# A change to a kernel

A Trainium2 kernel in raw Bass. Each change is traced through the code before it is run; then its result is given, and at the end why.

## The inputs

From the reference program:

~~~python
kernel_name = 'mk_gnn_resnorm_d4_gnn_r32_080f7c'
~~~

The reference program's inputs, by name, type and shape:

~~~text
x: float32 [50000, 160]
src: int32 [50000]
dst: int32 [50000]
edge_attr_16: float32 [50000, 16]
edge_attr_3: float32 [50000, 3]
edge_attr_4: float32 [50000, 4]
edge_attr_64: float32 [50000, 64]
edge_attr_8: float32 [50000, 8]
node_vec1: float32 [50000, 1]
L0_gnn_ln1_w0: float32 [64]
L0_gnn_ln1_b0: float32 [64]
L0_gnn_ln1_w1: float32 [32]
L0_gnn_ln2_w0: float32 [64]
L0_gnn_ln2_b0: float32 [64]
L0_gnn_ln2_w1: float32 [32]
L0_gnn_msrc_ws: float32 [64, 64]
L0_gnn_msrc_wv: float32 [32, 32]
L0_gnn_mdst_ws: float32 [64, 64]
L0_gnn_mdst_bs: float32 [64]
L0_gnn_mdst_wv: float32 [32, 32]
L0_gnn_rw1: float32 [64, 64]
L0_gnn_rb1: float32 [64]
L0_gnn_rg1: float32 [64]
L0_gnn_rbe1: float32 [64]
L0_gnn_rw2: float32 [64, 64]
L0_gnn_rb2: float32 [64]
L0_gnn_rg2: float32 [64]
L0_gnn_rbe2: float32 [64]
L0_gnn_rw3: float32 [64, 224]
L0_gnn_roff: float32 [224]
L0_gnn_lin_ws: float32 [96, 128]
L0_gnn_lin_bs: float32 [128]
L0_gnn_lin_wv: float32 [128, 32]
L0_gnn_alpha_dot: float32 [8, 8]
L0_gnn_proj_ws: float32 [64, 64]
L0_gnn_proj_bs: float32 [64]
L0_gnn_proj_wv: float32 [32, 32]
L0_gnn_f1_ws: float32 [64, 192]
L0_gnn_f1_bs: float32 [192]
L0_gnn_f1_wv: float32 [32, 64]
L0_gnn_f2_ws: float32 [128, 64]
L0_gnn_f2_bs: float32 [64]
L0_gnn_f2_wv: float32 [64, 32]
L1_gnn_Wfc1: float32 [16, 64]
L1_gnn_Wfc2: float32 [64, 192]
L1_gnn_Wsc0: float32 [64, 64]
L1_gnn_Wsc1: float32 [32, 32]
L1_gnn_Wl1_0: float32 [64, 64]
L1_gnn_Wl1_1: float32 [32, 32]
L1_gnn_Wl2_s: float32 [96, 64]
L1_gnn_Wl2_v: float32 [96, 32]
L1_gnn_Wa: float32 [96, 1]
L2_gnn_sc_w0: float32 [64, 64]
L2_gnn_sc_w1: float32 [32, 32]
L2_gnn_lin1_w0: float32 [64, 64]
L2_gnn_lin1_w1: float32 [32, 32]
L2_gnn_fc_w1: float32 [8, 64]
L2_gnn_fc_w2: float32 [64, 192]
L2_gnn_lin2_w0: float32 [96, 64]
L2_gnn_lin2_w1: float32 [96, 32]
L2_gnn_lin3_w: float32 [96, 1]
L3_gnn_lin1_ws: float32 [64, 64]
L3_gnn_lin1_wv: float32 [32, 32]
L3_gnn_fc_w1: float32 [64, 64]
L3_gnn_fc_w2: float32 [64, 224]
L3_gnn_sc_ws: float32 [64, 96]
L3_gnn_sc_wv: float32 [32, 32]
L3_gnn_lin2_ws: float32 [96, 96]
L3_gnn_lin2_wv: float32 [128, 32]
~~~

## The kernel

This version passes the check below. Parts that the changes do not touch are left out, as marked.

~~~python
from contextlib import ExitStack
import numpy as np
import concourse.bass as bass
from concourse import mybir
F32 = mybir.dt.float32
I32 = mybir.dt.int32
ALU = mybir.AluOpType
ACT = mybir.ActivationFunctionType
AX_X = mybir.AxisListType.X
P = 128
CHUNK = 512
TILES = CHUNK // P
# ... lines 13 to 15 left out
XD = 4 * D
XW = XD + 8
# ... lines 18 to 69 left out
LAYERS = {1: (16, 0.25, 192, 2, 65), 2: (8, 1.0 / float(np.sqrt(8.0)), 192, 2, 65),
          3: (64, I8, 224, 3, 96)}
class Signal:
    def __init__(self, sem, unit=1, credit=2):
        self.sem, self.unit, self.count, self.credit = sem, unit, credit, credit
    def after(self, n):
        return (n + self.count) * self.unit
# ... lines 77 to 80 left out
        self.g, self.slot, self.quad, self.half, self.quarter = g, k % 2, k % 4, half, quarter
def pipeline(eng, chunks, stages):
    most = max(d for _, d in stages)
    lead = most + (-most) % 4
    rounds = (chunks - lead) // 4
    def static(t):
        for stage, d in stages:
            if 0 <= t - d < chunks:
                stage(Step(t - d, t - d, (t - d) // 2, (t - d) // 4))
    for t in range(lead):
        static(t)
    with eng.Fori(0, rounds) as i:
        for k in range(4):
            for stage, d in stages:
                c = lead + k - d
                stage(Step(i * 4 + c, c, i * 2 + c // 2, i + c // 4))
    for t in range(lead + 4 * rounds, chunks + most):
        static(t)
def ahead(g, k, chunks):
    return min(g + k, chunks) if type(g) is int else g + k
def gnn_kernel(nc, inp, out):
    chunks = inp["x"].shape[0]
# ... lines 103 to 120 left out
    with ctx:
        src_table, dst_table = dram("src_table", [nodes, D]), dram("dst_table", [nodes, D])
        x_rows = [inp["x"]] + [dram(f"x_rows_{k}", [chunks, P, XW]) for k in (1, 2, 3)]
# ... lines 124 to 129 left out
        tops_dram = dram("tops_dram", [HEADS, 2, nodes])
        unit_dram = dram("unit_dram", [P, tiles * 6])
        w_all = sb("w_all", [P, WCOLS])
        def W(name, rows=None, cols=None):
            r, c = SHAPES[name]
            r0, r1 = rows or (0, r)
            c0, c1 = cols or (0, c)
            return w_all[r0:r1, OFFSETS[name] + c0:OFFSETS[name] + c1]
        ident = W("ident")
        power = sb("power", [P, 3 * TILES])
        half_pi = sb("half_pi", [P, 1])
        join_mask = sb("join_mask", [P, TILES, tiles])
        idx = two("edge_idx", [P, 2 * TILES], I32)
        node_idx = two("node_idx", [P, TILES, SLOT], I32)
        where = two("where", [P, 4 * TILES + SLOT], I32)
        dst_row = two("dst_row", [P, TILES, P], I32)
        attr = four("attr", [P, TILES, 6])
        xin = four("xin", [P, XW])
        xt = sb("xt", [P, XD])
        scal_e = two("scal_e", [P, 2 * P])
        radial = two("radial", [P, TILES, 224])
        tmp = [sb(f"tmp_{k}", [P, TILES * 96]) for k in range(4)]
        work, y = two("work", [P, TILES, D]), two("y", [P, TILES, D])
        aux = two("aux", [P, TILES, AGG])
        gate = two("gate", [P, TILES, 96])
        stats = four("stats", [P, 96])
        fm, bm = two("fm", [HEADS, CHUNK]), two("bm", [HEADS, CHUNK])
        psum = ctx.enter_context(nc.psum_tensor("banks", [P, 8, 512], F32))
# ... lines 158 to 164 stand in the diff
            return ap.rearrange("p (i t c) -> p i t c", i=3, t=TILES)
        def tiled(k, cols):
            return psum[:, k:k + 2, :].rearrange("p b (t c) -> p (b t) c", t=2)[:, :, 0:cols]
        ready = signal("ready", 1, 1)
        attr_in, unit_in = slots("attr_in", 16), slots("unit_in", 16)
        all_vec_in, length_sb = signal("all_vec_in", 16, 0), signal("length_sb", 1, 0)
        idx_in = slots("idx_in", 16)
        scal_in, place_of_in = slots("scal_in", 16), slots("place_of_in", 32)
        ids_in = [signal(f"ids_in_{k}", 16, 2) for k in range(4)]
        edges_in = [signal(f"edges_in_{k}", 64, 0) for k in range(4)]
        rows_in, rows_b_in = slots("rows_in", 64, 0), slots("rows_b_in", 64, 0)
        pre_in, table_out, hid_in, vec_in = (slots("pre_in", 16), slots("table_out", 32),
                                             slots("hid_in", 16), slots("vec_in", 16))
        weights_in, placed = slots("weights_in", 64, 0), slots("placed", 64, 0)
        place_in = slots("place_in", 16)
        sums_out = slots("sums_out", 16)
        node_in, out_out, ets_out = slots("node_in", 16), slots("out_out", 16), slots("ets_out", 16)
        node_out = [signal(f"node_out_{k}", 16, 2) for k in range(4)]
        of_quad = [len(range(k, chunks, 4)) for k in range(4)]
        of_pair = [len(range(k, chunks // 2, 2)) for k in range(2)]
        soft_in = [signal(f"soft_in_{k}", 48, 2) for k in range(4)]
        cols_in = [signal(f"cols_in_{k}", 16, 2) for k in range(2)]
        soft_values = [signal(f"soft_values_{k}", 16, 2) for k in range(4)]
        pre_quad = [signal(f"pre_quad_{k}", 16, 2) for k in range(4)]
        values_quad = [signal(f"values_quad_{k}", 16, 2) for k in range(4)]
        tops_quad = [signal(f"tops_quad_{k}", 32, 2) for k in range(4)]
        xt_mm, xt_sb = signal("xt_mm"), signal("xt_sb")
        hid_mm, hid_sb = signal("hid_mm"), signal("hid_sb")
# ... lines 193 to 196 left out
        mid_step, pre_step, sum_step = signal("mid_step"), signal("pre_step"), signal("sum_step")
# ... lines 198 to 226 left out
            def after(self, n):
                return self.sig.after(self.first + n)
# ... lines 229 to 248 left out
        def messages(dve, chain, es, ev, w, attr6, to, with_scalar, crossed):
# ... lines 250 to 277 left out
            if crossed:
# ... lines 279 to 297 left out
        def edge_layer(layer):
            fan, radial_scale, w_cols, parts, v_at = LAYERS[layer]
            crossed = layer == 3
            table, scalars = e_rows[layer], inp[f"scal_e{layer}"]
            steps = 9 + 4 * crossed
            cols, row_steps = v_at + 96, 2
            PART = ((0, P), (1, P), (0, 96))
            with ExitStack() as own, nc.Block() as block:
                erow = [sb(f"erow_{layer}_{k}", [P, TILES, EROW + 65], own=own) for k in range(4)]
                mid = two(f"mid_{layer}", [P, TILES, 256 + 96 * crossed], own=own)
                mid_t, hid_p = sb(f"turned_{layer}", [P, parts, CHUNK], own=own), sb(f"hid_p_{layer}", [P, 2 * P], own=own)
# ... lines 309 to 313 left out
                def _(sp):
                    def load_ids(s):
                        precompute(sp, pre_step.after((s.g - 3) * 2))
                        sp.wait_ge(ready.sem, 1)
                        sp.wait_ge(pre_step.sem, pre_step.after((s.g - 3) * 2))
                        sp.dma_start(ids[s.quad][:], inp["edge_idx"][bass.ds(s.g, 1)].rearrange("o p t -> (o p) t")) \
                            .then_inc(ids_in[s.quad].sem, 16)
                    def load_edges(s):
                        precompute(sp, hid_mm.after(s.g - 1), pre_step.after((s.g - 1) * 2))
# ... lines 323 to 327 left out
                        sp.wait_ge(pre_step.sem, pre_step.after((s.g - 1) * 2))
# ... lines 329 to 334 left out
                    pipeline(sp, chunks, [(load_ids, 0), (load_edges, 1), (lambda s: store_sums(sp, s, s.g, layer, res), 6)])
# ... lines 336 to 338 left out
                def _(pool):
# ... lines 340 to 349 left out
                    pipeline(pool, chunks, [(gather, 0)])
                @block.tensor
                def _(pe):
                    def hidden(s):
                        precompute(pe, scal_in[s.slot].after(s.half + 1), hid_sb.after(s.g), part_sb.after(parts * (s.g - 3) + 2))
# ... lines 355 to 357 left out
                        pe.wait_ge(part_sb.sem, part_sb.after(parts * (s.g - 3) + 2))
                        pe.matmul(bank(1, P, 2 * P), W(f"fc1_{layer}"), scal_e[s.slot][:, :],
                                  start=True, stop=True).then_inc(hid_mm.sem, 1)
                    def turn_part(s, k):
                        b, n = PART[k]
                        if k == 0:
                            pe.wait_ge(mid_step.sem, mid_step.after((s.g + 1) * steps))
                            pe.wait_ge(part_sb.sem, part_sb.after(parts * s.g))
                        elif k == 1:
                            pe.wait_ge(hid_sb.sem, hid_sb.after(ahead(s.g, 3, chunks)))
                        else:
                            pe.wait_ge(part_sb.sem, part_sb.after(parts * s.g + 1))
                        for t in range(TILES):
                            last = pe.transpose(psum[0:n, b, t * P:(t + 1) * P],
                                                mid[s.slot][:, t, k * P:k * P + n], ident)
                        last.then_inc(part_mm.sem, 1)
                    def weights(s):
                        pe.wait_ge(hid_sb.sem, hid_sb.after(s.g + 1))
                        pe.wait_ge(w_sb.sem, w_sb.after(s.g))
                        for k in range(2):
                            for h in range(2):
                                last = pe.matmul(psum[:, 2 + h, k * w_cols:(k + 1) * w_cols],
                                                 hid_p[h * 64:(h + 1) * 64, k * P:(k + 1) * P],
                                                 W(f"fc2_{layer}", (h * 64, h * 64 + 64), (h * w_cols, h * w_cols + w_cols)),
                                                 start=True, stop=True)
                        last.then_inc(w_mm.sem, 1)
                    def sums(s):
                        precompute(pe, rows_step.after((s.g + 1) * row_steps), res_sb.after(s.g))
                        pe.wait_ge(ready.sem, 1)
                        pe.wait_ge(rows_step.sem, rows_step.after((s.g + 1) * row_steps))
                        pe.wait_ge(res_sb.sem, res_sb.after(s.g))
                        for t in range(TILES):
                            last = pe.matmul(tiled(6, cols)[:, t], segs[s.quad][:, t, :], rows[s.slot][:, t, 0:cols],
                                             start=True, stop=True)
                        last.then_inc(sums_mm.sem, 1)
                    def linear(s):
                        pe.wait_ge(part_sb.sem, part_sb.after(parts * (s.g + 1)))
                        pe.wait_ge(linear_sb.sem, linear_sb.after(s.g))
                        to = tiled(4, cols + C1)
                        for t in range(TILES):
                            cut = slice(t * P, (t + 1) * P)
                            if crossed:
                                pe.matmul(to[:, t, v_at:cols], mid_t[0:96, 2, cut], W("lc3"), start=True, stop=True)
                            pe.matmul(to[:, t, 0:v_at + C1], mid_t[:, 0, cut], W(f"la{layer}"),
                                      start=not crossed, stop=True, skip_group_check=crossed)
                            last = pe.matmul(to[:, t, v_at + C1:cols + C1], mid_t[:, 1, cut], W(f"lb{layer}"),
# ... lines 404 to 411 stand in the diff
                        act.wait_ge(hid_mm.sem, hid_mm.after(s.g + 1))
                        act.wait_ge(w_mm.sem, w_mm.after(s.g))
                        act.activation(hid_p[:, :], bank(1, P, 2 * P), ACT.Silu, scale=radial_scale) \
                            .then_inc(hid_sb.sem, 1)
                    def weights(s):
                        act.wait_ge(w_mm.sem, w_mm.after(s.g + 1))
                        act.wait_ge(mid_step.sem, mid_step.after((s.g - 1) * steps))
                        act.activation(radial[s.slot][:, :, 0:w_cols].rearrange("p (t b) c -> p b t c", b=2),
                                       psum[:, 2:4, 0:2 * w_cols].rearrange("p b (t c) -> p b t c", t=2), ACT.Copy) \
                            .then_inc(w_sb.sem, 1)
                    def wrap(s):
                        act.wait_ge(edges_in[s.quad].sem, edges_in[s.quad].after(s.quarter + 1))
                        act.activation(erow[s.quad][:, :, EROW:EROW + 64], erow[s.quad][:, :, 1 + C0:1 + C0 + 64],
                                       ACT.Copy).then_inc(wrap_sb.sem, 1)
                    def copy_part(s, k):
                        b, n = PART[k]
                        act.wait_ge(part_mm.sem, part_mm.after(parts * s.g + k + 1))
                        act.wait_ge(linear_mm.sem, linear_mm.after(s.g))
                        act.activation(mid_t[0:n, k, :], bank(b, n), ACT.Copy).then_inc(part_sb.sem, 1)
                    def linear(s):
                        act.wait_ge(linear_mm.sem, linear_mm.after(s.g + 1))
                        act.wait_ge(sums_mm.sem, sums_mm.after(s.g - 1))
                        act.activation(rows[s.slot][:], tiled(4, cols + C1), ACT.Copy).then_inc(linear_sb.sem, 1)
                    def sums(s):
                        act.wait_ge(sums_mm.sem, sums_mm.after(s.g + 1))
                        act.wait_ge(sums_out[s.slot].sem, sums_out[s.slot].after(s.half))
# ... lines 438 to 445 stand in the diff
                        chain = Chain(pre_step, s.g, 2)
                        dve.wait_ge(chain.sem, chain.after(0))
                        dve.wait_ge(place_of_in[s.slot].sem, place_of_in[s.slot].after(s.half + 1))
                        dve.wait_ge(ids_in[s.quad].sem, ids_in[s.quad].after(s.quarter + 1))
                        dve.wait_ge(sums_mm.sem, sums_mm.after(s.g - 3))
                        chain.did(dve.tensor_tensor(
                            segs[s.quad][:], dst_row[s.slot][:], spread(ids[s.quad][:, TILES:], 2, [P, TILES, P]),
                            ALU.is_equal).then_inc(chain.sem, 1))
                        dve.wait_ge(edges_in[s.quad].sem, edges_in[s.quad].after(s.quarter + 1))
                        chain.did(dve.tensor_tensor(
                            attr[s.quad][:], attr[s.quad][:],
                            erow[s.quad][:, :, 0:1].broadcast_to([P, TILES, 6]), ALU.mult).then_inc(chain.sem, 1))
                        chain.end()
                    def message(s):
                        chain = Chain(mid_step, s.g, steps)
                        dve.wait_ge(chain.sem, chain.after(0))
                        dve.wait_ge(pre_step.sem, pre_step.after((s.g + 1) * 2))
                        if crossed:
                            dve.wait_ge(wrap_sb.sem, wrap_sb.after(s.g + 1))
                        dve.wait_ge(w_sb.sem, w_sb.after(s.g + 1))
                        dve.wait_ge(part_mm.sem, part_mm.after(parts * (s.g - 1)))
                        m = mid[s.slot]
                        vec_to, cross_to = (m[:, :, a:b].rearrange("p t (i c) -> p t i c", i=3)
                                            for a, b in ((96, 192), (256, 352) if crossed else (0, 96)))
                        es, ev = erow[s.quad][:, :, 1:1 + C0], erow[s.quad][:, :, 1 + C0:EROW + 64 * crossed]
                        messages(dve, chain, es, ev.rearrange("p t (i c) -> p t i c", c=C1), radial[s.slot], attr[s.quad],
                                 (m, m[:, :, 192:256], vec_to, cross_to), True, crossed)
# ... lines 473 to 485 left out
                    pipeline(dve, chunks, [(message, 1), (spread_outer, 3), (prepare, 0)])
            for sig in (hid_mm, hid_sb, w_mm, w_sb, linear_mm, linear_sb, sums_mm, res_sb):
                sig.passed(chunks)
            if crossed:
# ... lines 490 to 495 left out
            for sig in (part_mm, part_sb):
                sig.passed(parts * chunks)
            rows_step.passed(row_steps * chunks)
            mid_step.passed(steps * chunks)
            pre_step.passed(2 * chunks)
# ... lines 501 to 518 left out
        def join(layer):
            cols, table = SUM_COLS[layer], seg_rows[layer]
            with ExitStack() as own, nc.Block() as block:
                join_h, join_t, join_o = (sb(f"join_{n}_{layer}", [P, TILES, cols], own=own)
                                          for n in ("heads", "tails", "sums"))
# ... lines 524 to 533 left out
                def _(pe):
                    pe.wait_ge(join_in.sem, join_in.after(2))
                    sums = tiled(0, cols)
                    for b in range(TILES):
                        of = join_mask[0:chunks].rearrange("p a (c t) -> p a t c", t=TILES)
                        for a in range(TILES):
                            last = pe.matmul(sums[0:chunks, b, :], of[:, a, b, :], join_t[0:chunks, a, :],
# ... lines 541 to 552 left out
        def load_nodes(sp, s, table, done, steps, pre_steps, turned=None):
            precompute(sp, done.after((s.g - 3) * steps), pre_step.after((s.g - 1) * pre_steps))
            sp.wait_ge(ready.sem, 1)
            sp.wait_ge(done.sem, done.after((s.g - 3) * steps))
            sp.wait_ge(pre_step.sem, pre_step.after((s.g - 1) * pre_steps))
# ... lines 558 to 573 left out
        def store_nodes(sp, s, table):
            precompute(sp, norm_sb.after(s.g + 1))
            sp.wait_ge(ready.sem, 1)
            sp.wait_ge(norm_sb.sem, norm_sb.after(s.g + 1))
            sp.dma_start(table[bass.ds(s.g, 1)].rearrange("o p c -> (o p) c"), xo[s.quad][:]) \
                .then_inc(node_out[s.quad].sem, 16)
        def store_e(sp, s, layer):
            precompute(sp, ets_sb.after(s.g + 1))
            sp.wait_ge(ready.sem, 1)
            sp.wait_ge(ets_sb.sem, ets_sb.after(s.g + 1))
            sp.dma_start(e_rows[layer][bass.ds(s.g * CHUNK, CHUNK), :].rearrange("(p t) c -> p t c", t=TILES),
                         ets[s.slot][:]).then_inc(ets_out[s.slot].sem, 16)
# ... lines 586 to 616 left out
        def final_norm(act, s):
            st = stats[s.quad]
            act.wait_ge(bias_sb.sem, bias_sb.after(s.g + 1))
            act.wait_ge(xt3_mm.sem, xt3_mm.after(s.g - 3))
            for t in range(TILES):
                for to, at, n in ((xo[s.quad][:, t * C0:(t + 1) * C0], 0, C0),
                                  (by_part(xo[s.quad][:, XS:XD])[:, :, t, :], C0, 3 * C1)):
                    of = yq[s.quad][:, t, at:at + n]
                    last = act.activation(to, of if at == 0 else of.rearrange("p (i c) -> p i c", i=3), ACT.Identity,
                                          bias=st[:, 40 + t:41 + t], scale=st[:, 36 + t:37 + t])
            last.then_inc(norm_sb.sem, 1)
        def turn_out(pe, s, to):
            precompute(pe, norm_sb.after(s.g + 1), xt3_sb.after(s.g))
            pe.wait_ge(ready.sem, 1)
            pe.wait_ge(norm_sb.sem, norm_sb.after(s.g + 1))
            pe.wait_ge(xt3_sb.sem, xt3_sb.after(s.g))
            turn(pe, to, xo[s.quad]).then_inc(xt3_mm.sem, 1)
        def mix_out(pe, s, layer, to):
            precompute(pe, xt3_sb.after(s.g + 1), ets_sb.after(s.g))
            pe.wait_ge(ready.sem, 1)
            pe.wait_ge(xt3_sb.sem, xt3_sb.after(s.g + 1))
            pe.wait_ge(ets_sb.sem, ets_sb.after(s.g))
            mix(pe, to, xt2, f"es{layer}", f"ev{layer}").then_inc(ets_mm.sem, 1)
        def copy_out(act, s, to):
            act.wait_ge(xt3_mm.sem, xt3_mm.after(s.g + 1))
            act.wait_ge(ets_mm.sem, ets_mm.after(s.g))
            act.activation(xt2[:, :], flat[:, to:to + XD], ACT.Copy).then_inc(xt3_sb.sem, 1)
        def rows_out(act, s, at):
            act.wait_ge(ets_mm.sem, ets_mm.after(s.g + 1))
            act.wait_ge(ets_out[s.slot].sem, ets_out[s.slot].after(s.half))
            act.activation(ets[s.slot][:, :, 0], xo[s.quad][:, XD:XD + TILES], ACT.Copy)
            act.activation(ets[s.slot][:, :, 1:1 + C0], by_tile(flat[:, at:at + XS]), ACT.Copy)
            act.activation(ets[s.slot][:, :, 1 + C0:].rearrange("p t (i c) -> p i t c", i=3),
                           by_part(flat[:, at + XS:at + XD]), ACT.Copy).then_inc(ets_sb.sem, 1)
        def node_layer(layer):
            table = x_rows[layer]
            sc_cols = 128 if layer < 3 else 192
            with_e = layer < 3
# ... lines 655 to 662 stand in the diff
                @block.sync
                def _(sp):
                    def store_out(s):
                        precompute(sp, norm_sb.after(s.g + 1))
                        sp.wait_ge(ready.sem, 1)
                        sp.wait_ge(norm_sb.sem, norm_sb.after(s.g + 1))
                        sp.dma_start(out[bass.ds(s.g * CHUNK, CHUNK), :].rearrange("(p t) c -> p t c", t=TILES),
# ... lines 670 to 679 stand in the diff
                        done = ets_out[k] if with_e else out_out[k]
                        sp.wait_ge(done.sem, done.after(chunks // 2))
                @block.tensor
                def _(pe):
                    def front(s):
                        precompute(pe, node_in[s.slot].after(s.half + 1), xt_sb.after(s.g))
                        pe.wait_ge(ready.sem, 1)
                        pe.wait_ge(node_in[s.slot].sem, node_in[s.slot].after(s.half + 1))
                        pe.wait_ge(xt_sb.sem, xt_sb.after(s.g))
# ... lines 689 to 701 stand in the diff
                    def front(s):
                        act.wait_ge(xt_mm.sem, xt_mm.after(s.g + 1))
                        act.wait_ge(sc_mm.sem, sc_mm.after(s.g))
                        act.activation(xt[:, :], flat[:, TURN:TURN + XD], ACT.Copy).then_inc(xt_sb.sem, 1)
                    def gates(s):
                        st = stats[s.quad]
                        act.wait_ge(pre_step.sem, pre_step.after((s.g + 1) * pre_steps))
                        act.wait_ge(sum_step.sem, sum_step.after((s.g - 1) * sum_steps))
                        if layer == 2:
                            act.activation(st[:, 60:64], st[:, 52:56], ACT.Sin)
                            act.activation(st[:, 64:68], st[:, 56:60], ACT.Sin, bias=half_pi[:, 0:1], scale=-1.0) \
                                .then_inc(gate_sb.sem, 1)
                        else:
                            act.activation(gate[s.slot][:, :, 0:64], aux[s.slot][:, :, 0:64], ACT.Silu)
                            act.activation(gate[s.slot][:, :, 64:96], aux[s.slot][:, :, 64:96], ACT.Tanh, scale=0.5) \
                                .then_inc(gate_sb.sem, 1)
                    def norm_out(s):
                        st = stats[s.quad]
                        act.wait_ge(bias_sb.sem, bias_sb.after(s.g + 1))
                        act.wait_ge(out_out[s.slot].sem, out_out[s.slot].after(s.half))
                        for t in range(TILES):
                            last = act.activation(work[s.slot][:, t, :], yq[s.quad][:, t, :], ACT.Identity,
                                                  bias=st[:, 40 + t:41 + t], scale=st[:, 36 + t:37 + t])
                        last.then_inc(norm_sb.sem, 1)
                    def roots(s):
                        st = stats[s.quad]
                        act.wait_ge(sum_step.sem, sum_step.after((s.g + 1) * sum_steps))
# ... lines 729 to 736 stand in the diff
                @block.gpsimd
                def _(pool):
                    pipeline(pool, chunks, [
                        (lambda s: gather_sums(pool, s, layer, sum_step, sum_steps), 0),
                        *[(lambda s: root(pool, s, 32, TILES, sum_step, sum_steps, root2_sb), 3)][:layer - 1]])
                @block.vector
                def _(dve):
                    def before(s):
                        chain = Chain(pre_step, s.g, pre_steps)
                        dve.wait_ge(chain.sem, chain.after(0))
                        st, sums, attrs = stats[s.quad], agg[s.quad], xin[s.quad][:, XD:XD + TILES]
                        dve.wait_ge(node_in[s.slot].sem, node_in[s.slot].after(s.half + 1))
                        dve.wait_ge(rows_in[s.slot].sem, rows_in[s.slot].after(s.half + 1))
                        dve.wait_ge(sum_step.sem, sum_step.after((s.g - 1) * sum_steps))
                        if layer == 1:
                            chain.did(dve.tensor_tensor(st[:, coef:coef + 4], sums[:, :, 0], xin[s.quad][:, XD + TILES:],
                                                        ALU.mult).then_inc(chain.sem, 1))
                        elif layer == 2:
                            angle, r, turns = st[:, 68:72], st[:, 52:56], st[:, 72:76]
                            two_pi = 2 * np.pi
                            p1 = float(np.float32(6.28125))
                            p2 = float(np.float32(np.floor((two_pi - p1) * 2 ** 22) / 2 ** 22))
                            p3 = float(np.float32(two_pi - p1 - p2))
                            nearest = 1.5 * 2.0 ** 23
                            k = chain.did(dve.scalar_tensor_tensor(angle, sums[:, :, 0], 0.1, attrs, ALU.mult, ALU.mult).then_inc(chain.sem, 1))
                            dve.wait_ge(chain.sem, chain.after(k))
                            k = chain.did(dve.tensor_scalar(turns, angle, 1 / two_pi, nearest, ALU.mult, ALU.add).then_inc(chain.sem, 1))
# ... lines 764 to 777 left out
                        else:
# ... lines 779 to 781 left out
                            chain.did(dve.tensor_tensor(z[:, :, 0:96], by_tile(flat[:, sc_s(s):sc_v(s)]), sums[:, :, 0:96],
                                                        ALU.add).then_inc(chain.sem, 1))
                            k = chain.did(dve.tensor_tensor(
                                *(ap[:, :, 96:].rearrange("p t (i c) -> p i t c", i=3) for ap in (z, sums)),
# ... lines 786 to 789 left out
                    def combine(s):
                        chain = Chain(sum_step, s.g, sum_steps)
                        dve.wait_ge(chain.sem, chain.after(0))
                        st, x, sums = stats[s.quad], xin[s.quad], agg[s.quad]
                        attrs, yy = x[:, XD:XD + TILES], yq[s.quad]
                        dve.wait_ge(pre_step.sem, pre_step.after((s.g + 1) * pre_steps))
                        dve.wait_ge(norm_sb.sem, norm_sb.after(s.g - 3))
                        if layer < 3:
# ... lines 798 to 817 left out
                            for t in range(TILES):
                                k = chain.did(dve.scalar_tensor_tensor(
                                    yy[:, t, :], sums[:, t, 1:D + 1], k2[:, t:t + 1], yy[:, t, :], ALU.mult, ALU.add).then_inc(chain.sem, 1))
# ... lines 821 to 833 left out
                        final_sums(dve, s, chain, x[:, XD:] if with_e else None)
# ... lines 835 to 841 left out
                    if layer == 1:
                        pipeline(dve, chunks, [(combine, 1), (over_root, 2), (before, 0)])
                    else:
                        pipeline(dve, chunks, [(lambda s: final_bias(dve, s), 3), (before, 0), (combine, 1)])
# ... lines 846 to 853 left out
            if with_e:
# ... lines 855 to 860 left out
            pre_step.passed(pre_steps * chunks)
            sum_step.passed(sum_steps * chunks)
        def node_pre():
            pre_steps, scale_steps = 2 * TILES + 4, 6
            with ExitStack() as own, nc.Block() as block:
# ... lines 866 to 869 left out
                def _(sp):
                    def load(s):
# ... lines 872 to 874 left out
                        sp.dma_start(xin[s.quad][:], x_rows[0][bass.ds(s.g, 1)].rearrange("o p c -> (o p) c")) \
# ... lines 876 to 883 left out
                    pipeline(sp, chunks, [(load, 0), (lambda s: load_place(sp, s), 0), (store, 5)])
# ... lines 885 to 887 left out
                def _(dve):
                    def statistics(s):
                        chain = Chain(pre_step, s.g, pre_steps)
# ... lines 891 to 926 left out
                    pipeline(dve, chunks, [(statistics, 0), (scale, 1)])
                @block.gpsimd
                def _(pool):
                    pipeline(pool, chunks, [(lambda s: place_rows(pool, s, (0, 1)), 0)])
# ... lines 931 to 933 left out
                def _(pe):
                    def front(s):
# ... lines 936 to 939 left out
                        turn(pe, TURN, normed[s.slot]).then_inc(xt_mm.sem, 1)
                    def back(s):
# ... lines 942 to 951 left out
                    pipeline(pe, chunks, [(front, 0), (back, 1)])
                @block.scalar
                def _(act):
                    def front(s):
                        act.wait_ge(xt_mm.sem, xt_mm.after(s.g + 1))
                        act.wait_ge(sc_mm.sem, sc_mm.after(s.g - 1))
                        act.activation(turned[s.slot][:, :], flat[:, TURN:TURN + XD], ACT.Copy).then_inc(xt_sb.sem, 1)
                    def back(s):
# ... lines 960 to 969 left out
                    def roots(s):
                        st = stats[s.quad]
                        act.wait_ge(pre_step.sem, pre_step.after((s.g + 1) * pre_steps))
                        act.activation(st[:, 40:48], st[:, 32:40], ACT.Sqrt).then_inc(root_sb.sem, 1)
                    pipeline(act, chunks, [(roots, 0), (front, 1), (back, 2)])
# ... lines 975 to 980 left out
            pre_step.passed(pre_steps * chunks)
            scale_step.passed(scale_steps * chunks)
        def edge_logits():
            steps, leaky_steps = 2 + 7 + 4, 5
            with ExitStack() as own, nc.Block() as block:
# ... lines 986 to 1000 left out
                def _(sp):
# ... lines 1002 to 1040 left out
                    pipeline(sp, chunks, [
# ... lines 1042 to 1048 left out
                def _(pool):
# ... lines 1050 to 1076 left out
                    pipeline(pool, chunks, [(gather, 3), (root_first, 0), (root, 2)])
                @block.tensor
                def _(pe):
# ... lines 1080 to 1128 left out
                    def weights(s, r):
# ... lines 1130 to 1153 left out
                    pipeline(pe, chunks, [
                        (lambda s: values(s, 0), 6), (r2, 3), (r1, 1), (h1, 0), (h2, 2), (lambda s: values(s, 1), 6),
                        (lambda s: variance(s, sq_1, 4, sq1_sb, v1_mm), 0), (lambda s: variance(s, sq_2, 5, sq2_sb, v2_mm), 2),
                        (messages_t, 5), (lambda s: weights(s, 0), 3), (logits, 8), (lambda s: weights(s, 1), 3)])
                @block.scalar
                def _(act):
# ... lines 1160 to 1198 left out
                    pipeline(act, chunks, [
# ... lines 1200 to 1209 left out
                def _(dve):
# ... lines 1211 to 1270 left out
                    def weights(s, r):
# ... lines 1272 to 1286 left out
                    pipeline(dve, chunks, [
                        (message, 4), (var1, 0), (var2, 2), (ln2, 3), (ln1, 1), (leaky, 7),
                        (lambda s: weights(s, 0), 3), (running_max, 8), (lambda s: weights(s, 1), 3)])
# ... lines 1290 to 1300 left out
        def edge_softmax():
            with ExitStack() as own, nc.Block() as block:
# ... lines 1303 to 1311 left out
                def _(sp):
                    def load(s):
                        c, edges = chunks - 1 - s.g, soft_in[s.quad]
                        precompute(sp, pre_step.after((s.g - 3) * 3), mid_step.after((s.g - 3) * 2))
                        sp.wait_ge(ready.sem, 1)
                        sp.wait_ge(pre_step.sem, pre_step.after((s.g - 3) * 3))
# ... lines 1318 to 1325 left out
                    def load_cols(s):
                        if s.quad % 2 == 0:
                            b = s.quad // 2
                            precompute(sp, pre_step.after((s.g - 2) * 3))
                            sp.wait_ge(ready.sem, 1)
                            sp.wait_ge(pre_step.sem, pre_step.after((s.g - 2) * 3))
                            sp.dma_start(cols[b][:], inp["dst_cols"][:, bass.ds((chunks - 2 - s.g) * TILES, 2 * TILES)]) \
                                .then_inc(cols_in[b].sem, 16)
                    pipeline(sp, chunks, [
# ... lines 1335 to 1339 left out
                def _(pool):
                    pipeline(pool, chunks, [(lambda s: place_rows(pool, s, (2, 3)), 0)])
# ... lines 1342 to 1344 left out
                def _(dve):
                    def maxima(s):
                        chain = Chain(pre_step, s.g, 3)
# ... lines 1348 to 1375 left out
                    pipeline(dve, chunks, [(maxima, 0), (weigh, 1)])
                @block.scalar
                def _(act):
                    def exponentials(s):
                        act.wait_ge(pre_step.sem, pre_step.after((s.g + 1) * 3))
# ... lines 1381 to 1388 left out
                    def sums(s):
# ... lines 1390 to 1393 left out
                    pipeline(act, chunks, [(exponentials, 0), (copy, 0), (sums, 2)])
                @block.tensor
                def _(pe):
# ... lines 1397 to 1405 left out
                    def sums(s):
# ... lines 1407 to 1412 left out
                    pipeline(pe, chunks, [(turn, 0), (sums, 1)])
            for sig in (xt_mm, xt_sb, sc_mm, gate_sb, res_sb):
                sig.passed(chunks)
            pre_step.passed(3 * chunks)
# ... lines 1417 to 1421 left out
        def node_first():
            den_steps, x1_steps, scale_steps, hidden_steps = 8, 2 * TILES + 8, 7, 2
            sum_steps = TILES + 2 * TILES + 1
# ... lines 1425 to 1427 left out
            with ExitStack() as own, nc.Block() as block:
# ... lines 1429 to 1435 left out
                def _(sp):
                    pipeline(sp, chunks, [
                        (lambda s: load_nodes(sp, s, x_rows[0], mid_step, x1_steps, den_steps), 0),
                        (lambda s: store_nodes(sp, s, x_rows[1]), 6), (lambda s: store_e(sp, s, 1), 7)])
# ... lines 1440 to 1444 left out
                def _(pe):
                    def turn_last(s):
# ... lines 1447 to 1449 left out
                        turn_out(pe, s, TURN)
                    def turn_norm(s):
# ... lines 1452 to 1455 left out
                        turn(pe, TURN, scaled[s.slot]).then_inc(xt2_mm.sem, 1)
                    def turn_sums(s):
                        precompute(pe, pre_step.after((s.g + 1) * den_steps), xt2_sb.after(s.g - 1))
                        pe.wait_ge(ready.sem, 1)
                        pe.wait_ge(pre_step.sem, pre_step.after((s.g + 1) * den_steps))
                        pe.wait_ge(xt2_sb.sem, xt2_sb.after(s.g - 1))
                        turn(pe, TURN, shares[s.slot]).then_inc(xt_mm.sem, 1)
                    def project(s):
                        read = sum_step.after((s.g - 2) * sum_steps - (sum_steps - TILES))
                        precompute(pe, ets_sb.after(s.g - 4), read)
                        pe.wait_ge(ready.sem, 1)
                        pe.wait_ge(xt_sb.sem, xt_sb.after(s.g + 1))
                        pe.wait_ge(sum_step.sem, read)
# ... lines 1469 to 1477 left out
                    def mix_last(s):
                        read = sum_step.after(ahead(s.g, 3, chunks) * sum_steps - (sum_steps - TILES))
                        precompute(pe, read)
                        pe.wait_ge(ready.sem, 1)
                        pe.wait_ge(sum_step.sem, read)
                        mix_out(pe, s, 1, SCA)
                    def hidden(s):
# ... lines 1485 to 1493 left out
                    def outputs(s):
                        read = mid_step.after(ahead(s.g, 3, chunks) * x1_steps - (x1_steps - 2))
                        precompute(pe, read, ets_sb.after(s.g - 2))
# ... lines 1497 to 1500 left out
                        pe.wait_ge(mid_step.sem, read)
# ... lines 1502 to 1511 left out
                    pipeline(pe, chunks, [(turn_last, 5), (turn_norm, 2), (outputs, 3), (hidden, 2), (turn_sums, 0),
                                          (mix_last, 5), (project, 0)])
                @block.scalar
                def _(act):
                    def norm(s):
                        act.wait_ge(sum_step.sem, sum_step.after((s.g + 1) * sum_steps))
                        act.wait_ge(node_out[s.quad].sem, node_out[s.quad].after(s.quarter))
                        act.activation(xo[s.quad][:, XD:], base[s.quad][:, TILES * D:], ACT.Copy)
                        final_norm(act, s)
                    def copy_norm(s):
                        act.wait_ge(xt2_mm.sem, xt2_mm.after(s.g + 1))
                        act.wait_ge(hidden_mm.sem, hidden_mm.after(s.g))
                        act.activation(xt1[:, :], flat[:, TURN:TURN + XD], ACT.Copy).then_inc(xt2_sb.sem, 1)
                    def copy_sums(s):
                        act.wait_ge(xt_mm.sem, xt_mm.after(s.g + 1))
                        act.wait_ge(sc_mm.sem, sc_mm.after(s.g))
                        act.activation(xt[:, :], flat[:, TURN:TURN + XD], ACT.Copy).then_inc(xt_sb.sem, 1)
                    def gates(s):
# ... lines 1530 to 1539 left out
                    pipeline(act, chunks, [
                        (lambda s: copy_out(act, s, TURN), 5), (squares_of, 1), (norm, 4), (copy_norm, 2),
                        (gates, 2), (copy_sums, 0), (lambda s: rows_out(act, s, SCA), 5)])
                @block.gpsimd
                def _(pool):
                    pipeline(pool, chunks, [
                        (lambda s: gather_sums(pool, s, 0, mid_step, x1_steps), 0),
                        (lambda s: root(pool, s, v_at, 2 * TILES, mid_step, x1_steps, root_sb), 2),
                        (lambda s: root(pool, s, 32, TILES, sum_step, sum_steps, root2_sb), 4)])
                @block.vector
                def _(dve):
                    def divide(s):
                        chain = Chain(pre_step, s.g, den_steps)
                        dve.wait_ge(chain.sem, chain.after(0))
                        sums, to, st, x = agg[s.quad], shares[s.slot], stats[s.quad], xin[s.quad]
# ... lines 1555 to 1557 left out
                        r, both, n = sums[:, :, D:D + HEADS], sums[:, :, D:SUMS], st[:, n_at:n_at + 4]
# ... lines 1559 to 1562 left out
                        c = chain.did(dve.scalar_tensor_tensor(n, sums[:, :, SUMS - 1], 1.0, x[:, XD:XD + TILES],
                                                               ALU.min, ALU.mult).then_inc(chain.sem, 1))
                        chain.did(dve.tensor_tensor(
                            to[:, 0:XS].rearrange("p (t h k) -> p t h k", t=TILES, h=HEADS),
                            sums[:, :, 0:C0].rearrange("p t (h k) -> p t h k", h=HEADS),
# ... lines 1568 to 1570 left out
                        for i in range(3):
                            chain.did(dve.tensor_tensor(
                                to[:, XS + i * P:XS + (i + 1) * P].rearrange("p (t h k) -> p t h k", t=TILES, h=HEADS),
                                sums[:, :, C0:D].rearrange("p t (h k i) -> p t h k i", h=HEADS, i=3)[:, :, :, :, i],
                                spread(r, 3, [P, TILES, HEADS, 4]), ALU.mult).then_inc(chain.sem, 1))
                        chain.end()
                    def residual(s):
# ... lines 1578 to 1581 left out
                        dve.wait_ge(sum_step.sem, sum_step.after((s.g - 2) * sum_steps))
                        dve.wait_ge(scale_step.sem, scale_step.after((s.g - 1) * scale_steps))
                        dve.wait_ge(norm_sb.sem, norm_sb.after(s.g - 3))
                        dve.wait_ge(pre_step.sem, pre_step.after((s.g + 1) * den_steps))
# ... lines 1586 to 1639 left out
                    def combine(s):
                        chain = Chain(sum_step, s.g, sum_steps)
# ... lines 1642 to 1653 left out
                    pipeline(dve, chunks, [(activate, 3), (lambda s: final_bias(dve, s), 4), (scale, 2), (residual, 1),
# ... lines 1655 to 1662 left out
            for sig, n in ((pre_step, den_steps), (mid_step, x1_steps), (scale_step, scale_steps),
                           (hidden_step, hidden_steps), (sum_step, sum_steps)):
                sig.passed(n * chunks)
        def setup():
            pen_cols = tiles + 1
            folds = (("norm1", "sd_s", "sd_b", 256), ("norm2", "f1", "f1_b", 256))
            loads, stores_after = 11, 11
# ... lines 1670 to 1672 left out
            with ExitStack() as own, nc.Block() as block:
# ... lines 1674 to 1689 left out
                def _(pool):
                    parts = 2 * TILES
                    for k in range(parts):
                        r = slice(k * P // parts, (k + 1) * P // parts)
                        pool.dma_start(w_all[r], inp["weights"][r]).then_inc(weights_in[k % 2].sem, 16)
                @block.sync
                def _(sp):
# ... lines 1697 to 1714 left out
                    sp.wait_ge(setup_in.sem, setup_in.after(loads))
# ... lines 1716 to 1721 left out
                def _(pe):
# ... lines 1723 to 1725 left out
                    for k, (norm, weights, bias, cols) in enumerate(folds):
                        for a in range(0, cols, 256):
                            to = psum[:, (k + a // 256), 0:256]
                            pe.matmul(to, W("sum_rows"), W(bias, cols=(a, a + 256)), start=True, stop=False)
                            pe.matmul(to, W(norm, cols=(0, P)), W(weights, cols=(a, a + 256)), start=False, stop=True) \
# ... lines 1731 to 1733 left out
                def _(dve):
# ... lines 1735 to 1743 left out
                    dve.wait_ge(setup_in.sem, setup_in.after(loads))
# ... lines 1745 to 1805 left out
                    for n, (norm, weights, bias, width) in enumerate(folds):
                        for a in range(0, width, 256):
                            k += 1
                            dve.wait_ge(setup_mm.sem, setup_mm.after(k))
                            chain.did(dve.tensor_copy(W(weights, cols=(a, a + 256)), psum[:, n + a // 256, 0:256]).then_inc(chain.sem, 1))
# ... lines 1811 to 1813 left out
                    for norm, weights in (("norm1", "sd_v"), ("norm2", "f1_v")):
                        chain.did(dve.tensor_scalar(W(weights), W(weights), W(norm, cols=(130, 131)), None, ALU.mult).then_inc(chain.sem, 1))
# ... lines 1816 to 1838 left out
        for layer in (1, 2, 3):
# ... lines 1840 to 1842 left out
def kernel(**inputs):
# ... lines 1844 to 1848 left out
    inp = {name: nc.dram_tensor(f"in_{name}", a.shape, mybir.dt.from_np(a.dtype), kind="ExternalInput").ap()
# ... lines 1850 to 1855 left out
def layout(inputs):
# ... lines 1857 to 1859 left out
    chunks, tiles = nodes // CHUNK, nodes // P
# ... lines 1861 to 1865 left out
    before = np.append(np.int32(-1), dst[:-1])
# ... lines 1867 to 1880 left out
    arrays = {
# ... lines 1882 to 1900 left out
        "weights": pack_weights(i),
# ... lines 1902 to 1979 left out
~~~

## The check

Each version is built for the chip and then run in the instruction-level simulator with its race detector on. The run must end, and the outputs must be finite and agree with the reference within bounds. A version can fail by a data race, a semaphore race, a deadlock, NaN or inf, wrong values, a read of memory that it has not written, or a refusal by the build. The simulator fills memory that was never written with NaN and refuses most reads of bytes that still belong to an earlier tile.

## Change 1, to the kernel above

~~~diff
--- before.py
+++ after.py
@@ -158,7 +158,7 @@
         def bank(k, rows=P, cols=512):
             return psum[0:rows, k, 0:cols]
         flat = psum[:, :, :].rearrange("p b c -> p (b c)")
-        TURN, TURN2 = 0, 2 * 512
+        TURN = 0
         def by_tile(ap):
             return ap.rearrange("p (t c) -> p t c", t=TILES)
         def by_part(ap):
@@ -404,8 +404,8 @@
                                              start=not crossed, stop=True, skip_group_check=crossed)
                         last.then_inc(linear_mm.sem, 1)
                     pipeline(pe, chunks, [
-                        (hidden, 0), (lambda s: turn_part(s, 0), 2), (lambda s: turn_part(s, 1), 2), (sums, 4), (weights, 0),
-                        *[(lambda s: turn_part(s, 2), 2)][:parts - 2], (linear, 2)])
+                        (hidden, 0), (lambda s: turn_part(s, 0), 2), (lambda s: turn_part(s, 1), 2),
+                        *[(lambda s: turn_part(s, 2), 2)][:parts - 2], (sums, 4), (weights, 0), (linear, 2)])
                 @block.scalar
                 def _(act):
                     def hidden(s):
@@ -438,8 +438,8 @@
                         act.activation(res[s.slot][:], tiled(6, cols), ACT.Copy) \
                             .then_inc(res_sb.sem, 1)
                     pipeline(act, chunks, [
-                        (hidden, 0), (lambda s: copy_part(s, 0), 2), (lambda s: copy_part(s, 1), 2), (weights, 0),
-                        *[(lambda s: copy_part(s, 2), 2)][:parts - 2], (sums, 4), *[(wrap, 0)][:crossed], (linear, 2)])
+                        (hidden, 0), (lambda s: copy_part(s, 0), 2), (lambda s: copy_part(s, 1), 2),
+                        *[(lambda s: copy_part(s, 2), 2)][:parts - 2], (weights, 0), (sums, 4), *[(wrap, 0)][:crossed], (linear, 2)])
                 @block.vector
                 def _(dve):
                     def prepare(s):
@@ -655,8 +655,9 @@
             pre_steps = {1: 1, 2: 9, 3: 3}[layer]
             sum_steps = {1: TILES + 4, 2: TILES + 5, 3: 4}[layer] + 2 * TILES + 1 + with_e
             coef, read = 48, 2 + (layer == 2)
+            at_turn, at_out = 640, 2560
             def sc_s(s):
-                return 2048 if with_e else 2048 + 1024 * s.slot
+                return 1280 + 640 * s.slot if with_e else 2048 + 1024 * s.slot
             def sc_v(s):
                 return sc_s(s) + 2 * sc_cols
             with nc.Block() as block:
@@ -670,10 +671,10 @@
                                      work[s.slot][:]).then_inc(out_out[s.slot].sem, 16)
                     loads = (lambda s: load_nodes(sp, s, table, sum_step, sum_steps, pre_steps, xt_mm), 0)
                     if with_e:
-                        pipeline(sp, chunks, [loads, (lambda s: store_nodes(sp, s, x_rows[layer + 1]), 6),
-                                              (lambda s: store_e(sp, s, layer + 1), 7)])
+                        pipeline(sp, chunks, [loads, (lambda s: store_nodes(sp, s, x_rows[layer + 1]), 5),
+                                              (lambda s: store_e(sp, s, layer + 1), 6)])
                     else:
-                        pipeline(sp, chunks, [loads, (store_out, 6)])
+                        pipeline(sp, chunks, [loads, (store_out, 5)])
                     for k in range(4 if with_e else 0):
                         sp.wait_ge(node_out[k].sem, node_out[k].after(of_quad[k]))
                     for k in range(2):
@@ -689,13 +690,15 @@
                         turn(pe, TURN, xin[s.quad]).then_inc(xt_mm.sem, 1)
                     def back(s):
                         pe.wait_ge(xt_sb.sem, xt_sb.after(s.g + 1))
-                        pe.wait_ge(sum_step.sem, sum_step.after((s.g - 1 + with_e) * sum_steps - with_e * (sum_steps - read)))
-                        pe.wait_ge(pre_step.sem, pre_step.after((s.g - 1) * pre_steps))
+                        if with_e:
+                            pe.wait_ge(sum_step.sem, sum_step.after((s.g - 1) * sum_steps - (sum_steps - read)))
+                        else:
+                            pe.wait_ge(pre_step.sem, pre_step.after((s.g - 1) * pre_steps))
                         mix(pe, sc_s(s), xt, f"ss{layer}", f"sv{layer}", sc_cols).then_inc(sc_mm.sem, 1)
                     stages = [(front, 0), (back, 0)]
                     if with_e:
-                        stages = [(front, 0), (lambda s: turn_out(pe, s, TURN2), 4), (back, 0),
-                                  (lambda s: mix_out(pe, s, layer + 1, 3072), 4)]
+                        stages = [(front, 0), (lambda s: turn_out(pe, s, at_turn), 4), (back, 0),
+                                  (lambda s: mix_out(pe, s, layer + 1, at_out), 4)]
                     pipeline(pe, chunks, stages)
                 @block.scalar
                 def _(act):
@@ -729,8 +732,8 @@
                         act.activation(st[:, 36:40], st[:, 32:36], ACT.Sqrt).then_inc(root2_sb.sem, 1)
                     stages = [*[(roots, 2)][:layer == 1], (front, 0)]
                     if with_e:
-                        stages += [(lambda s: copy_out(act, s, TURN2), 4), *[(gates, 0)][:layer - 1],
-                                   (lambda s: final_norm(act, s), 3), (lambda s: rows_out(act, s, 3072), 4)]
+                        stages += [(lambda s: copy_out(act, s, at_turn), 4), *[(gates, 0)][:layer - 1],
+                                   (lambda s: final_norm(act, s), 3), (lambda s: rows_out(act, s, at_out), 4)]
                     else:
                         stages += [(norm_out, 3), (gates, 0)]
                     pipeline(act, chunks, stages)
~~~

### Trace

1. Hunks.
 - `TURN2` is removed and `TURN = 0` stays.
 - PE stages of the edge layer: `turn_part(s, 2)` moves ahead of `sums` and `weights`. Banks 0, 2, 3, 6 and 7 and part_mm are concerned.
 - ACT stages: `copy_part(s, 2)` moves ahead of `weights`. part_sb and w_sb are concerned.
 - node_layer: `at_turn, at_out = 640, 2560`; for layers 1 and 2 `sc_s` becomes `1280 + 640 * s.slot`.
 - SP stores: stage 6 to 5, and 7 to 6.
 - PE `back`: one wait instead of two. With with_e it is on sum_step one chunk later; in layer 3 it is on pre_step only.
 - `turn_out`, `mix_out`, `copy_out` and `rows_out` take the new offsets.

2. Edge reorder, layers 1 and 2. `parts` is 2, so `[:parts - 2]` is empty. Both lists give the old order: hidden, part 0, part 1, sums, weights, linear on PE. Nothing changes there.

3. Edge reorder, layer 3, round t = 10: can it deadlock?
 - PE runs hidden(10), turn0(8), turn1(8), turn2(8), sums(6), weights(10), linear(8).
 - ACT runs hidden(10), copy0(8), copy1(8), copy2(8), weights(10), sums(6), wrap(10), linear(8).
 - turn1(8) waits for hid_sb 11, which ACT hidden(10) gives. That needs hid_mm 11 and w_mm 10, both earlier on PE.
 - turn2(8) waits for part_sb 3*8+1 = 25, which copy0(8) gives. copy2(8) waits for part_mm 27, which turn2(8) gives, and linear_mm 8 from PE round 9.
 - turn0(8) needs message(8) complete. That needs w_sb 9 from ACT round 8.
 - PE weights(10) waits for w_sb 10, from ACT round 9. No edge points forward, so the order is live. Bank 0 is written by turn2 only after copy0 has read it, and turn0(9) waits for part_sb 27.

4. SP store stages. In round t SP does load(t), then store_nodes(t-5), then store_e(t-6). Store of chunk 5 at t = 10 waits for norm_sb 6, which ACT final_norm does in its round 8. store_e(4) waits for ets_sb 5, from rows_out(4) in round 8. Rounds 8 need loads up to 8 only, already issued. The tail, `range(lead + 4 * rounds, chunks + most)`, still drains every stage. In layer 3 store_out(5) waits for norm_out(5), ACT round 8. These are live too.

5. The `back` wait. With with_e, chunk g waits for (g-1)*sum_steps - (sum_steps - read) = (g-2)*sum_steps + read. That is chunk g-2's combine past its first `read` steps. Chunk g-2 used the same slot, so the element reuse is covered if the reads lie in those steps; the combine lines that read them are left out. In layer 3 the printed read of `flat[:, sc_s(s):sc_v(s)]` is in `before`, and pre_step (g-1)*pre_steps covers chunk g-2. Whether layer 3's combine reads that region is not visible, though its addition is in `before`.

6. Sizes of the new map. The erow slices and `by_part` fit C0 = 64, C1 = 32, D = 160, so XD = 640 and XS = 256. With sc_cols 128, `sc_v` is `sc_s + 256`, and three vector parts of 128 end the region at 640. In fp32 columns:
 - TURN 0 to 640: banks 0 and 1
 - at_turn 640 to 1280: banks 1 and 2
 - sc slot 0, 1280 to 1920: banks 2 and 3
 - sc slot 1, 1920 to 2560: banks 3 and 4
 - at_out 2560 to 3200: banks 5 and 6

 No bytes overlap. With 128-column pieces no output crosses a bank, since every start is a multiple of 128; the bodies of `turn` and `mix` are left out. Before the change the regions took banks 0-1, 2-3, 4-5 and 6-7, with no bank shared.

7. Does anything keep two engines out of bank 1? Take layer 1 or 2, round 8.
 - PE: front(8) writes 0 to 640 and increments xt_mm to 9. The next PE instruction group is turn_out(4), which writes 640 to 1280.
 - turn_out(4) waits for norm_sb 5 and xt3_sb 4. norm_sb 5 comes from final_norm(4), in ACT round 7. xt3_sb 4 comes from copy_out(3), in ACT round 7. It does not wait for xt_sb 9.
 - ACT: front(8) waits for xt_mm 9 and sc_mm 8, then reads `flat[:, TURN:TURN + XD]`, which includes 512 to 640 in bank 1.
 - So once xt_mm is 9, ACT reads bank 1 while PE transposes into bank 1 at 640 to 1024. Both cover the same partitions. Nothing orders them in either direction. The static first case is t = 4, turn_out(0) beside ACT front(4).

8. The Trainium skill, on its PSUM page, states that two engines on the same bank and quadrant at once raise PSUM_COLLISION even at disjoint columns, and that the hardware does not arbitrate. The disjoint columns of step 6 therefore do not help.

9. Other shared banks. The copy_out(4) read of bank 2 (1024 to 1280) stands beside back(8), slot 0, writing 1280 to 1536 in bank 2. back(8) waits for xt_sb 9 and sum_step only, while ACT runs copy_out(4) right after front(8); xt_sb 9 is exactly what releases PE at that point. That is a second unordered pair. Bank 3 holds sc slot 0's tail and slot 1's head: back(g) waits for chunk g-2's reads only, so DVE combine(g-1) may read slot 1 in bank 3 while PE writes slot 0. That is a third pair. at_out has banks 5 and 6 to itself.

10. Weighing. The reorders and the store stages close, and the data dependencies by element hold as far as printed. The fault met first is the unordered PE write and ACT read of bank 1 in node layer 1, at turn_out(0) beside front(4), with banks 2 and 3 following. The forecast is a race report on a PSUM bank. The remaining chance is a detector that compares only bytes, in which case the version would pass.

Verdict before the run: it fails with a data race (chance of passing: 20 in 100).

### Result

The version failed with a data race.

~~~text
PsumBankConflict: PSUM bank conflict (core 0): PE WRITE(banks) and the earlier DVE READ(banks) both use PSUM bank 3, partitions 0-31, and nothing orders them: the earlier instruction is DVE instruction #10673 and engine PE is only synchronized with DVE instructions through #10670.
Prior Instruction I-13223 : DVE TensorTensor out=[dt.float32@y_0_set+64:[[640, 128], [32, 3], [160, 4], [1, 32]]] in=[dt.float32@banks_set+1536:[[4096, 128], [1, 384]], dt.float32@xin_0_set+640:[[648, 128], [0, 3], [1, 4], [0, 32]]] op=AluOpType.mult  update:S[sum_step]++1
Current Instruction I-12429 :  PE Matmult wait:S[sum_step]>=1354 out=[dt.float32@banks_set+1920:[[4096, 128], [1, 128]]] in=[dt.float32@w_all_set+5167:[[8112, 128], [1, 128]], dt.float32@xt_set:[[640, 128], [1, 128]]] start_tensor_calc=True stop_tensor_calc=True tile_size=(128, 128) tile_position=(0, 0) 
~~~

## Trying a fix

Step 9's third pair, slots mirrored: DVE reads slot 0's vector part, columns 1536 to 1919, while PE writes slot 1 from 1920, both in bank 3. The slots need separate banks, as layer 3 has; steps 7 and 9's PE/ACT pairs in banks 1 and 2 need ordering.

~~~diff
--- before.py
+++ after.py
@@ -656,7 +656,7 @@
             sum_steps = {1: TILES + 4, 2: TILES + 5, 3: 4}[layer] + 2 * TILES + 1 + with_e
             coef, read = 48, 2 + (layer == 2)
-            at_turn, at_out = 640, 2560
+            at_turn, at_out = TURN, 1024
             def sc_s(s):
-                return 1280 + 640 * s.slot if with_e else 2048 + 1024 * s.slot
+                return 2048 + 1024 * s.slot
             def sc_v(s):
                 return sc_s(s) + 2 * sc_cols
@@ -698,5 +698,5 @@
                     stages = [(front, 0), (back, 0)]
                     if with_e:
-                        stages = [(front, 0), (lambda s: turn_out(pe, s, at_turn), 4), (back, 0),
+                        stages = [(front, 0), (back, 0), (lambda s: turn_out(pe, s, at_turn), 4),
                                   (lambda s: mix_out(pe, s, layer + 1, at_out), 4)]
                     pipeline(pe, chunks, stages)
~~~

The sc slots take banks 4-5 and 6-7, `at_out` banks 2-3. Both turns share banks 0-1: `back` waits for front's copy before `turn_out` writes, and `mix_out` waits for `copy_out` before the next front. After the last `front` the tail has none to collide with, and no new wait points forward. Layer 3's relaxed `back` and its edge reorder, not reached before, remain the risk, along with left-out reads; passing is likely. Chance of passing: 85 in 100.

The patched version passed the check.

The pass confirms the bank separation and the PE order together; no hunk was tested alone, nor was the patched version run on a chip. It cures the fault and keeps two `sc` slots. It gives up the packed map and `turn_out`'s overlap with `front`'s copy, and puts `turn_out` behind `back`'s `sum_step` wait. "The slots need separate banks" is too strong: a wait for chunk g-1's reads also orders them. "Need ordering" is too strong as well: separate banks also do, and they are what clears the bank 2 pair here.

## Why change 1 failed

The deciding rule is one engine at a time per PSUM bank and quadrant, from the message and the Trainium skill's PSUM page. Before the change one `sc` slot lay in banks 4-5, and `back` waited for chunk g-1's reads. That page measures an error and wrong read data on trn2, disjoint columns included, so a chip would likely be harmed when the accesses coincide (not run).

The trace in hindsight. Step 9 decided it, as its third pair: "back(g) waits for chunk g-2's reads only". The run shows the opposite slot parity of that pair.

Step 10 is false in "The fault met first is the unordered PE write and ACT read of bank 1": the message names bank 3, PE against DVE. Step 7 has the round right but the word "static" wrong in "The static first case is t = 4": `most` is 4 and `lead` is 4, so t = 4 lies in the first `Fori` trip. Step 1 words the new wait wrongly as "one chunk later": its threshold is lower by `sum_steps`, so it names one chunk earlier, as step 5 works out.

The bank 1 and bank 2 pairs stand by the code, but no run shows them. The patched version removes both: the two turns share banks 0-1 in an order that `back` and `mix_out` enforce, and `sc` has banks 4-5 and 6-7.

Steps 5 and 6 rested on left-out lines. The failing run settles that DVE reads the region in a step counted by `sum_step`, and that the checker compares banks.

To carry over. When PSUM regions are moved, list the banks and quadrants of every region, and check that each cross-engine pair sharing a bank and a quadrant is ordered, including the other slot of a double buffer whose wait was loosened by one chunk.
